# A change to a kernel

A Trainium2 kernel in Tile for eight cores. Each change is traced through the code before it is run; then its result is given, and at the end why.

## The inputs

From the reference program:

~~~python
kernel_name = 'mk_decoder_preln_d1_seqx_r4_25435a'
~~~

The reference program's inputs, by name, type and shape, before any split over the cores:

~~~text
x: bfloat16 [8, 512, 256]
ctx_1024: bfloat16 [8, 64, 256]
L0_attn_Wq: bfloat16 [256, 256]
L0_attn_bq: bfloat16 [256]
L0_attn_Wk: bfloat16 [256, 256]
L0_attn_bk: bfloat16 [256]
L0_attn_Wv: bfloat16 [256, 256]
L0_attn_bv: bfloat16 [256]
L0_attn_Wo: bfloat16 [256, 256]
L0_xattn_ln_gamma: bfloat16 [256]
L0_xattn_ln_beta: bfloat16 [256]
L0_xattn_w_q: bfloat16 [256, 1024]
L0_xattn_w_kv: bfloat16 [256, 2048]
L0_xattn_w_out: bfloat16 [1024, 256]
L0_xattn_b_out: bfloat16 [256]
L0_xattn_gate: bfloat16 [1]
L0_ffn_proj: bfloat16 [256, 16]
L0_ffn_C1: bfloat16 [16, 128]
L0_ffn_Win1: bfloat16 [257, 128]
L0_ffn_Wout1: bfloat16 [1024, 128]
L0_ffn_C2: bfloat16 [16, 128]
L0_ffn_Win2: bfloat16 [1025, 128]
L0_ffn_Wout2: bfloat16 [256, 128]
~~~

## The kernel

This version passes the check below. Parts that the changes do not touch are left out, as marked.

~~~python
import numpy as np
import ml_dtypes
import concourse.bass as bass
import concourse.tile as tile
from concourse import mybir
from concourse.kernels.custom_comms.mesh import tile_mesh_allgather_device
BF = mybir.dt.bfloat16
F32 = mybir.dt.float32
AF = mybir.ActivationFunctionType
OP = mybir.AluOpType
AX = mybir.AxisListType
def input_shard_spec():
    b = ("core_a", "core_b", "hbm")
    return {"x": (b, None, None), "ctx_1024": (b, None, None)}
def _consts():
    bf = ml_dtypes.bfloat16
    ident = np.eye(128, dtype=np.float32)
    blk = np.zeros((128, 8, 16), np.float32)
    for hp in range(8):
        blk[:64, hp, 2 * hp] = 1.0
        blk[64:, hp, 2 * hp + 1] = 1.0
    sel = np.zeros((128, 8, 128), np.float32)
# ... lines 23 to 28 left out
    invk = np.tile(1.0 / np.arange(1, 17, dtype=np.float32), (128, 1))
    kv = np.tile(np.arange(1, 17, dtype=np.float32), (128, 1))
# ... lines 31 to 35 left out
BOOST = (0.0, 0.0, 0.0, 0.0)
class _Op:
    __slots__ = ("alts", "deps", "rel", "prio", "end", "eng", "boost", "users", "left", "ready")
    def __init__(self, alts, deps, rel):
        self.alts, self.deps, self.rel = alts, deps, rel
        self.users = []
        for d in deps:
            d.users.append(self)
class _Plan:
    COLD = 8.0
    def __init__(self):
        self.ops, self.lw, self.rd = [], {}, {}
        self.boost = 0.0
    def op(self, eng, dur, fn, r=(), w=(), rel=0.0):
        return self.flex([(eng, dur, fn)], r, w, rel)
    def flex(self, alts, r=(), w=(), rel=0.0):
        deps = []
        for k in r:
            if k in self.lw:
                deps.append(self.lw[k])
        for k in w:
            deps.extend(self.rd.get(k, ()))
            if k in self.lw:
                deps.append(self.lw[k])
        o = _Op(alts, list({id(d): d for d in deps}.values()), rel)
        o.boost = self.boost
        for k in r:
            self.rd.setdefault(k, []).append(o)
        for k in w:
            self.lw[k] = o
            self.rd[k] = []
        self.ops.append(o)
        return o
    @staticmethod
    def lat(a, b):
        if a == b:
            return 0.0 if a == "PE" else 0.12
        return 0.2
# ... lines 74 to 108 left out
def kernel(tc, ins, outs):
    nc = tc.nc
    V, S, G, T, SP = nc.vector, nc.scalar, nc.gpsimd, nc.tensor, nc.sync
# ... lines 112 to 117 left out
    with ExitStack() as es:
        cp = es.enter_context(tc.tile_pool(name="const", bufs=1))
        wp = es.enter_context(tc.tile_pool(name="work", bufs=4))
        ps = es.enter_context(tc.tile_pool(name="ps", bufs=2, space=bass.MemoryType.PSUM))
        pools = [es.enter_context(tc.tile_pool(name=f"pm{k}", bufs=1, space=bass.MemoryType.PSUM)) for k in range(4)]
        def const(shape, dt, name):
            return cp.tile(shape, dt, name=name)
        def slot():
            return ps.tile([128, 1024], F32, name="slot")
        turn = [0]
        banks = [(1, 2, 3)]
        def misc(shape, dt=F32, k=None):
            if k is None:
                turn[0] += 1
                k = banks[0][turn[0] % len(banks[0])]
            return pools[k].tile(list(shape), dt, name=f"misc{k}")
# ... lines 134 to 157 left out
        def two(n):
            return ins[n].rearrange("(a p) e -> p a e", p=128)
        V.memset(rows[:], 0.0)
        V.memset(wqkT[:], 0.0)
# ... lines 162 to 167 left out
        S.dma_start(out=cb[:, 0:136], in_=cb_d[:, 0:136])
        SP.dma_start(out=x_sb[:, 2:4, :], in_=xv[:, 2:4, :])
        S.dma_start(out=wqk[:, 1], in_=two("L0_attn_Wk"))
        S.preload_act_table_set("natural_log_exp_and_others")
        SP.dma_start(out=rv[0:4, :, 0:16], in_=ins["L0_attn_bq"].rearrange("(g j d) -> g j d", g=4, j=4))
        SP.dma_start(out=rv[4:8, :, 0:16], in_=ins["L0_attn_bk"].rearrange("(g j d) -> g j d", g=4, j=4))
        SP.dma_start(out=wqk[:, 0], in_=two("L0_attn_Wq"))
        SP.dma_start(out=wv[:], in_=two("L0_attn_Wv"))
        G.dma_start(out=bvb[:], in_=ins["L0_attn_bv"][:].unsqueeze(0).broadcast_to([128, 256]))
        G.dma_start(out=cf[:], in_=cf_d[:, :])
        SP.dma_start(out=wo[:], in_=two("L0_attn_Wo"))
# ... lines 179 to 185 left out
        G.dma_start(out=rows2[0:2, :], in_=ins["L0_xattn_ln_gamma"].rearrange("(a p) -> a p", a=2))
        G.dma_start(out=rows2[2:4, :], in_=ins["L0_xattn_ln_beta"].rearrange("(a p) -> a p", a=2))
        G.dma_start(out=rows2[4:5, :], in_=ins["L0_ffn_Win1"][256:257, :])
        G.dma_start(out=rows2[5:6, :], in_=ins["L0_ffn_Win2"][1024:1025, :])
        G.dma_start(out=gb[:, 0:256], in_=ins["L0_xattn_b_out"][:].unsqueeze(0).broadcast_to([128, 256]))
        G.dma_start(out=gb[:, 256:257], in_=ins["L0_xattn_gate"][:].unsqueeze(0).broadcast_to([128, 1]))
        G.dma_start(out=cb[:, 136:], in_=cb_d[:, 136:])
        G.memset(qbd[2][:], 0.0)
# ... lines 194 to 202 left out
        blk = cb[:, 136:264].rearrange("p (a c) -> p a c", a=8)
        sel = cb[:, 264:].rearrange("p (a c) -> p a c", a=8)
        invk = cf[:, 0:16]
        kvec = cf[:, 16:32]
        m32 = cf[:, 32:64]
        _eps = {}
        def epsc(v):
            if v not in _eps:
                t = const([128, 1], F32, f"eps{len(_eps)}")
                V.memset(t[:], v)
                _eps[v] = t
            return _eps[v][:]
        for v in (1e-5, 1e-10, float(-np.log(2.0))):
            epsc(v)
        def stats(src, n, name, eps, scale=1.0, lnb=0.0):
            st = wp.tile([128, n, 6], F32, name=name + "st")
            mv = wp.tile([128, n, 2], F32, name=name + "mv")
            for i, s in enumerate(src):
                V.bn_stats(st[:, i, :], s)
                V.bn_aggr(mv[:, i, :], st[:, i, :])
            lr = wp.tile([128, n], F32, name=name + "lr")
            r = wp.tile([128, n], F32, name=name + "r")
            S.activation(lr[:], mv[:, :, 1], AF.Ln, bias=epsc(eps), scale=scale)
            S.activation(r[:], lr[:], AF.Exp, scale=-0.5, bias=lnb)
            return mv, r
        xnT = const([128, 2, 512], BF, "xnT")
        cols = const([128, 8], F32, "cols")
        ms = tc.manual_schedule(engines={mybir.EngineType.PE, mybir.EngineType.Activation, mybir.EngineType.DVE})
        ms.__enter__()
        def wTp(w, ec, k):
            p = misc([128, 256], BF, k=k)
            for fc in range(2):
                T.transpose(p[:, fc * 128 : fc * 128 + 128], wqk[:, w, fc, ec * 128 : ec * 128 + 128], ident)
            return p
        def wTc(w, ec, p):
            S.copy(wqkT[:, w, ec, :, 0:16], p.rearrange("p (h d) -> p h d", h=16))
        def xnp(h, mv0, r0):
            p = misc([128, 2, 256], BF, k=2 + h)
            for i in range(2):
                xn = wp.tile([128, 256], BF, name="xn", bufs=4)
                V.tensor_scalar(xn[:], x_sb[:, 2 * h + i, :], mv0[:, i, 0:1], r0[:, i : i + 1], op0=OP.subtract, op1=OP.mult)
                for ec in range(2):
                    T.transpose(p[:, ec, i * 128 : i * 128 + 128], xn[:, ec * 128 : ec * 128 + 128], ident)
            return p
# ... lines 247 to 263 left out
        pl = _Plan()
        op, flex = pl.op, pl.flex
        cell = {}
        def mm_bank(k, shape, dt=F32):
            def alloc():
                cell[("bank", k)] = misc(shape, dt, k=k)
                return cell[("bank", k)]
            return alloc, lambda: cell[("bank", k)]
        def bank(k):
            return ("bank", k)
        turn2 = [0]
        def nextbank():
            turn2[0] += 1
            return banks[0][turn2[0] % len(banks[0])]
        slots_n = [0]
        def new_slot():
            n = slots_n[0]
            slots_n[0] += 1
            return n
        def evac(dst, get, key_r, key_w, cv, ca):
            flex([("DVE", cv, lambda: V.tensor_copy(dst, get())), ("ACT", ca, lambda: S.copy(dst, get()))], r=[key_r], w=[key_w])
        QT = const([128, 4, 4, 128], BF, "QT")
        KT = const([128, 4, 512], BF, "KT")
        def kproj(g, eng):
            k = nextbank()
            al, get = mm_bank(k, [128, 512])
            def f():
                p = al()
                for ec in range(2):
                    T.matmul(p[:], lhsT=wqkT[:, 1, ec, 4 * g : 4 * g + 4, :].rearrange("p h d -> p (h d)"), rhs=xnT[:, ec, :], start=ec == 0, stop=ec == 1)
            op("PE", 0.53, f, w=[bank(k)])
            if eng == "ACT":
                op("ACT", 0.57, lambda: S.activation(KT[:, g, :], get()[:], AF.Identity, bias=cols[:, 4 + g : 5 + g]), r=[bank(k)], w=[("KT", g)])
            else:
                op("DVE", 0.66, lambda: V.tensor_scalar(KT[:, g, :], get()[:], cols[:, 4 + g : 5 + g], None, op0=OP.add), r=[bank(k)], w=[("KT", g)])
        def qproj(i):
            k = nextbank()
            al, get = mm_bank(k, [128, 512])
            def f():
                p = al()
                for g in range(4):
                    for ec in range(2):
                        T.matmul(p[:, g * 128 : g * 128 + 128], lhsT=wqkT[:, 0, ec, 4 * g : 4 * g + 4, :].rearrange("p h d -> p (h d)"), rhs=xnT[:, ec, i * 128 : i * 128 + 128], start=ec == 0, stop=ec == 1)
            op("PE", 0.53, f, w=[bank(k)])
            if i == 0:
                def f0():
                    for j in range(4):
                        V.tensor_scalar(qbd[0][32 * j : 32 * j + 32, 0, j, :], get()[32 * j : 32 * j + 32, 0:128], cols[32 * j : 32 * j + 32, 0:1], None, op0=OP.add)
                op("DVE", 0.78, f0, r=[bank(k)], w=[("qbd", 0, 0)])
            op("DVE", 0.6, lambda: V.tensor_tensor(QT[:, i], get()[:].rearrange("p (g q) -> p g q", g=4), cols[:, 0:4].unsqueeze(2).broadcast_to([128, 4, 128]), op=OP.add), r=[bank(k)], w=[("QT", i)])
            for ga, gb_ in ((1, 2), (2, 4)) if i == 0 else ((0, 1), (1, 2), (2, 4)):
                def fc(ga=ga, gb_=gb_):
                    for j in range(4):
                        G.tensor_copy(qbd[i % 3][32 * j : 32 * j + 32, ga:gb_, j, :], QT[32 * j : 32 * j + 32, i, ga:gb_, :])
                op("POOL", 0.92 if gb_ - ga == 1 else 1.35, fc, r=[("QT", i)], w=[("qbd", i % 3, g) for g in range(ga, gb_)], rel=5.0 if i == 0 else 8.0)
# ... lines 319 to 322 left out
        kproj(1, "DVE")
        def transp4(src, dst, key, rel=0.0):
            k = nextbank()
            al, get = mm_bank(k, [128, 2, 256], BF)
            def f():
                p = al()
                for ec in range(2):
                    for fc in range(2):
                        T.transpose(p[:, ec, fc * 128 : fc * 128 + 128], src[:, fc, ec * 128 : ec * 128 + 128], ident)
            op("PE", 0.27, f, w=[bank(k)], rel=rel)
            evac(dst, lambda: get()[:], bank(k), key, 0.33, 0.44)
        wvT = const([128, 2, 256], BF, "wvT")
        def vproj(kt):
            k = nextbank()
            al, get = mm_bank(k, [128, 256])
            def f():
                p = al()
                for ec in range(2):
                    T.matmul(p[:], lhsT=xnT[:, ec, kt * 128 : kt * 128 + 128], rhs=wvT[:, ec, :], start=ec == 0, stop=ec == 1)
            op("PE", 0.26, f, r=["wvT"], w=[bank(k)])
            op("DVE", 0.335, lambda: V.tensor_tensor(Vs[:, kt, :, 0:16], get().rearrange("p (h d) -> p h d", h=16), bvb.rearrange("p (h d) -> p h d", h=16), op=OP.add), r=[bank(k)], w=[("Vs", kt)])
        transp4(wv, wvT[:], "wvT")
        for kt in range(4):
# ... lines 346 to 348 left out
        qproj(1)
        atts = {}
        chk = const([128, 4, 16], F32, "chk")
        chkx = const([16, 4, 128], F32, "chkx")
        P16 = [const([128, 2, 4, 128], BF, f"P{u}") for u in range(16)]
        def sa(i):
            att = wp.tile([128, 256], BF, name="att", bufs=4)
            atts[i] = att
            al_o, get_o = mm_bank(i, [128, 16, 17])
            Ps = [P16[(8 * i + u) % 16] for u in range(8)]
            def s_step(u):
                g, kh = u // 2, u % 2
                n = new_slot()
                def f():
                    sl = slot()
                    cell[("slot", n)] = sl
                    for k2 in range(2):
                        kt = 2 * kh + k2
                        mk = 0 if (i == 0 and kt == 3) else 4 if (i == 3 and kt == 0) else None
                        T.matmul(sl[:, k2 * 512 : k2 * 512 + 512], lhsT=KT[:, g, kt * 128 : kt * 128 + 128], rhs=qbd[i % 3][:, g].rearrange("p j q -> p (j q)"), start=True, stop=mk is None)
                        if mk is not None:
                            q = 0 if mk == 0 else 127
                            T.matmul(sl[:, k2 * 512 : k2 * 512 + 512].rearrange("p (j q) -> p j q", j=4)[:, :, q : q + 1], lhsT=ident, rhs=mrow[:, mk : mk + 4], start=False, stop=True)
                op("PE", 0.55, f, r=[("KT", g), ("qbd", i % 3, g)], w=[("slot", n % 2), "slotorder"])
                op("ACT", 0.93, lambda: S.activation(Ps[u].rearrange("p a b c -> p (a b c)"), cell[("slot", n)][:], AF.Exp, scale=0.25), r=[("slot", n % 2)], w=[("P", (8 * i + u) % 16)])
            def pv(g, hs_):
                def f():
                    o = al_o() if (g == 0 and hs_[0] == 0) else get_o()
                    for j in hs_:
                        for kt in range(4):
                            T.matmul(o[:, 4 * g + j, :], lhsT=Ps[2 * g + kt // 2][:, kt % 2, j, :], rhs=Vs[:, kt, 4 * g + j, :], start=kt == 0, stop=kt == 3)
                op("PE", 0.21, f, r=[("P", (8 * i + 2 * g) % 16), ("P", (8 * i + 2 * g + 1) % 16)] + [("Vs", kt) for kt in range(4)], w=[bank(i)])
            for u in range(8):
                s_step(u)
            pl.boost = BOOST[i]
            for g in range(4):
                pv(g, (0, 1))
                pv(g, (2, 3))
            def fn():
                o = get_o()
                r = chk[:, i, :]
                V.reciprocal(r, o[:, :, 16])
                V.tensor_tensor(
                    att.rearrange("p (j d) -> p j d", j=16),
                    o[:, :, 0:16],
                    r.unsqueeze(2).broadcast_to([128, 16, 16]),
                    op=OP.mult,
                )
            op("DVE", 0.65, fn, r=[bank(i)], w=[("att", i)])
            pl.boost = 0.0
        def sa_safe(i):
            att = wp.tile([128, 256], BF, name="att", bufs=4)
# ... lines 401 to 404 left out
            for h in range(16):
# ... lines 406 to 412 left out
                m = wp.tile([128, 1], F32, name="fm")
                pq = wp.tile([128, 512], BF, name="fpq", bufs=2)
                pT = wp.tile([128, 4, 128], BF, name="fpT", bufs=2)
# ... lines 416 to 427 left out
        def xa_safe(x2T, pn):
# ... lines 429 to 432 left out
            m = wp.tile([128, 16], F32, name="fxm")
            d = wp.tile([128, 16], F32, name="fxd")
            xs = wp.tile([128, 16, 64], F32, name="fxs", bufs=1)
            pq = wp.tile([128, 1024], BF, name="fxq", bufs=1)
# ... lines 437 to 448 left out
        U = const([128, 8, 256], BF, "U")
# ... lines 450 to 454 left out
        cols2 = const([128, 6], F32, "cols2")
# ... lines 456 to 458 left out
        th = const([128, 1], F32, "th")
        def pre(shape, dt, dur, fmm, r=(), rel=0.0):
            k = nextbank()
            al, get = mm_bank(k, shape, dt)
            op("PE", dur, lambda: fmm(al()), r=list(r), w=[bank(k)], rel=rel)
            return k, get
        def precompute():
            def f(p):
                for ec in range(2):
                    T.transpose(p[:, ec, :], ctx[:, ec * 128 : ec * 128 + 128], ident[0:64, 0:64])
# ... lines 469 to 471 left out
                def f(p, w=w):
                    for hp in range(8):
                        for ec in range(2):
                            T.matmul(p[:, hp, :], lhsT=wkv[:, ec, w * 1024 + hp * 128 : w * 1024 + hp * 128 + 128], rhs=ctxT[:, ec, :], start=ec == 0, stop=ec == 1)
                k, get = pre([128, 8, 64], F32, 0.55, f, ["ctxT"], 3.5)
                for a in range(2):
                    op("DVE", 0.6, lambda a=a, w=w, get=get: V.tensor_copy(kvbd[64 * a : 64 * a + 64, w, :, 64 * a : 64 * a + 64], get()[64 * a : 64 * a + 64]), r=[bank(k)], w=[("kv", w, a)])
            for q in range(2):
                def f(p, q=q):
                    for h4 in range(4):
                        for ec in range(2):
                            hp = 4 * q + h4
                            T.transpose(p[:, h4, ec * 128 : ec * 128 + 128], wxq[:, ec, hp * 128 : hp * 128 + 128], ident)
                k, get = pre([128, 4, 256], BF, 0.53, f, rel=5.0)
                evac(wxqT[:, 4 * q : 4 * q + 4, :], lambda get=get: get()[:], bank(k), ("wxqT", q), 0.6, 0.95)
            transp4(wo, woT[:], "woT")
            def f(p):
                T.transpose(p[:], rows2[0:6, :], ident[0:6, 0:6])
            k, get = pre([128, 6], BF, 0.05, f, rel=8.5)
            op("DVE", 0.07, lambda get=get: V.tensor_copy(cols2[:], get()[:]), r=[bank(k)], w=["cols2"])
            for ec in range(2):
                for q in range(2):
                    def f(p, ec=ec, q=q):
                        for h4 in range(4):
                            hp = 4 * q + h4
                            T.matmul(p[:, h4, :], lhsT=wxqT[:, hp, ec * 128 : ec * 128 + 128], rhs=kvbd[:, 0, hp, :], start=True, stop=True)
                    k, get = pre([128, 4, 128], F32, 0.27, f, [("wxqT", q), ("kv", 0, 0), ("kv", 0, 1)])
                    evac(Gm[:, ec, q * 512 : q * 512 + 512], lambda get=get: get().rearrange("p a b -> p (a b)"), bank(k), ("Gm", ec, q), 0.6, 0.48)
            op("ACT", 0.1, lambda: S.activation(e2[:], gb[:, 256:257], AF.Exp, scale=2.0), w=["e2"], rel=10.5)
            def f():
                V.tensor_scalar(e2[:], e2[:], 1.0, None, op0=OP.add)
                V.reciprocal(e2[:], e2[:])
                V.tensor_scalar(th[:], e2[:], -2.0, 1.0, op0=OP.mult, op1=OP.add)
            op("DVE", 0.5, f, r=["e2"], w=["th"])
            op("POOL", 0.9, lambda: G.tensor_scalar(bt[:], gb[0:1, 0:256], th[0:1, :], None, op0=OP.mult), r=["th"], w=["bt"])
            for q in range(4):
                def f(p, q=q):
                    for h2 in range(2):
                        T.matmul(p[:, h2, :], lhsT=kvbd[:, 1, 2 * q + h2, :], rhs=wxo[:, 2 * q + h2, :], start=True, stop=True)
                k, get = pre([128, 2, 256], F32, 0.27, f, [("kv", 1, 0), ("kv", 1, 1)], 6.5)
                flex([
                    ("DVE", 0.66, lambda q=q, get=get: V.tensor_scalar(U[:, 2 * q : 2 * q + 2, :], get()[:], th[:], None, op0=OP.mult)),
                    ("ACT", 0.57, lambda q=q, get=get: S.activation(U[:, 2 * q : 2 * q + 2, :], get()[:], AF.Copy, scale=th[:])),
                ], r=[bank(k), "th"], w=[("U", q)])
            def f(p):
                for o8 in range(8):
                    T.transpose(p[:, o8, :], wout1[:, o8, :], ident)
            k, get = pre([128, 8, 128], BF, 0.53, f, rel=9.0)
            evac(wout1T[:], lambda get=get: get().rearrange("p a b -> p (a b)"), bank(k), "wout1T", 0.6, 0.95)
            def f(p):
                for o2 in range(2):
                    T.transpose(p[:, o2, :], wout2[:, o2, :], ident)
# ... lines 524 to 529 left out
        def xa(i, safe=False):
            att = atts[i]
            B = bank(i)
            actz1, actz2 = i == 3, i >= 2
            wt = lambda shape, dt, name: wp.tile(shape, dt, name=name)
# ... lines 535 to 539 left out
            x2 = wt([128, 256], F32, "x2")
            cur = {}
            def key(n):
                return (n, i)
            def new(shape, dt=F32):
                cur["p"] = misc(shape, dt, k=i)
                return cur["p"]
            def get():
                return cur["p"]
            def T2(src):
                def f():
                    p = new([128, 2, 128], BF)
                    for c in range(2):
                        T.transpose(p[:, c, :], src[:, c * 128 : c * 128 + 128], ident)
                return f
            def ev(dst, g, kr, kw, cv, ca):
                flex([("DVE", cv, lambda: V.tensor_copy(dst, g())), ("ACT", ca, lambda: S.copy(dst, g()))], r=[kr], w=[kw])
            def ln(name, eps, scale, actz):
                st = wt([128, 6], F32, name + "st")
                mv = wt([128, 2], F32, name + "mv")
                lr = wt([128, 1], F32, name + "lr")
                r = wt([128, 1], F32, name + "r")
                z = wt([128, 256], BF, name + "z")
                nmr = wt([128, 1], F32, name + "nmr")
                op("DVE", 0.33, lambda: V.bn_stats(st[:], get()[:]), r=[B], w=[key(name + "st")])
                op("DVE", 0.08, lambda: V.bn_aggr(mv[:], st[:]), r=[key(name + "st")], w=[key(name + "mv")])
                op("ACT", 0.19, lambda: S.activation(lr[:], mv[:, 1:2], AF.Ln, bias=epsc(eps), scale=scale), r=[key(name + "mv")], w=[key(name + "lr")])
                op("ACT", 0.1, lambda: S.activation(r[:], lr[:], AF.Exp, scale=-0.5), r=[key(name + "lr")], w=[key(name + "r")])
                if actz:
                    op("DVE", 0.07, lambda: V.tensor_scalar(nmr[:], mv[:, 0:1], r[:], -1.0, op0=OP.mult, op1=OP.mult), r=[key(name + "r")], w=[key(name + "nmr")])
                    op("ACT", 0.36, lambda: S.activation(z[:], get()[:], AF.Identity, bias=nmr[:], scale=r[:]), r=[B, key(name + "nmr")], w=[key(name + "z")])
                else:
                    op("DVE", 0.45, lambda: V.tensor_scalar(z[:], get()[:], mv[:, 0:1], r[:], op0=OP.subtract, op1=OP.mult), r=[B, key(name + "r")], w=[key(name + "z")])
                return z
            op("PE", 0.14, T2(att), r=[("att", i)], w=[B])
            ev(attT[:], lambda: get()[:], B, key("attT"), 0.2, 0.27)
            def x1_mm(y, start, stop):
                T.matmul(y[:], lhsT=ident, rhs=x_sb[:, i, :], start=start, stop=False)
                for fc in range(2):
                    T.matmul(y[:], lhsT=attT[:, fc, :], rhs=woT[:, fc, :], start=False, stop=stop and fc == 1)
            op("PE", 0.4, lambda: x1_mm(new([128, 256]), True, True), r=[key("attT"), "woT"], w=[B])
            z1_ = ln("l1", 1e-10, 1.0 + 1e-5, actz1)
            op("PE", 0.14, T2(z1_), r=[key("l1z")], w=[B])
            for ec in range(2):
                flex([
                    ("DVE", 0.25, lambda ec=ec: V.tensor_scalar(x2T[:, ec, :], get()[:, ec, :], cols2[:, ec : 1 + ec], cols2[:, 2 + ec : 3 + ec], op0=OP.mult, op1=OP.add)),
                    ("ACT", 0.27, lambda ec=ec: S.activation(x2T[:, ec, :], get()[:, ec, :], AF.Identity, bias=cols2[:, 2 + ec : 3 + ec], scale=cols2[:, ec : 1 + ec])),
                ], r=[B, "cols2"], w=[key(f"x2T{ec}")])
            n = 8 if i == 3 else 4
            if safe:
                op("PE", 9.0, lambda: xa_safe(x2T, pn), r=[key("x2T0"), key("x2T1")], w=[key(f"pn{h0}") for h0 in range(0, 8, n)])
            for h0 in () if safe else range(0, 8, n):
                sn = new_slot() if i == 3 else None
                K = [("slot", sn % 2), "slotorder"] if i == 3 else [B]
                def f(h0=h0):
                    s_ = cur["p"] = slot() if i == 3 else misc([128, 512], k=i)
                    for h4 in range(n):
                        hp = h0 + h4
                        for ec in range(2):
                            T.matmul(s_[:, h4 * 128 : h4 * 128 + 128], lhsT=Gm[:, ec, hp * 128 : hp * 128 + 128], rhs=x2T[:, ec, :], start=ec == 0, stop=ec == 1)
                op("PE", 0.135 * n, f, r=[key("x2T0"), key("x2T1")] + [("Gm", ec, q) for ec in range(2) for q in range(2)], w=K)
                op("ACT", 0.48 if n == 4 else 0.93, lambda h0=h0: S.activation(px[:, h0 : h0 + n, :].rearrange("p a b -> p (a b)"), get()[:], AF.Exp, scale=0.125), r=K[:1], w=[key(f"px{h0}")])
            pxk = [key(f"px{h0}") for h0 in range(0, 8, n)]
            def f():
                den = new([16, 128])
                for hp in range(8):
                    T.matmul(den[:], lhsT=blk[:, hp, :], rhs=px[:, hp, :], start=hp == 0, stop=hp == 7)
            if not safe:
                op("PE", 0.62, f, r=pxk, w=[B], rel=11.5)
                ld = wt([16, 128], F32, "ld")
                rT = wt([16, 128], BF, "rT")
                op("ACT", 0.16, lambda: S.activation(ld[:], get()[:], AF.Ln), r=[B], w=[key("ld")])
                op("DVE", 0.2, lambda: V.tensor_copy(chkx[:, i, :], get()[:]), r=[B], w=[key("chkx")])
                op("ACT", 0.2, lambda: S.activation(rT[:], ld[:], AF.Exp, scale=-1.0), r=[key("ld")], w=[key("rT")])
                for h0 in range(0, 8, n):
                    sn = new_slot() if i == 3 else None
                    K = [("slot", sn % 2), "slotorder"] if i == 3 else [B]
                    def f(h0=h0):
                        cur["p"] = (slot() if i == 3 else misc([128, 512], k=i)).rearrange("p (a b) -> p a b", b=128)
                        for h4 in range(n):
                            T.matmul(cur["p"][:, h4, :], lhsT=sel[0:16, h0 + h4, :], rhs=rT[:], start=True, stop=True)
                    op("PE", 0.085 * n, f, r=[key("rT")], w=K)
                    op("DVE", 0.61 if n == 4 else 1.14, lambda h0=h0: V.tensor_tensor(pn[:, h0 : h0 + n, :], px[:, h0 : h0 + n, :], get()[:], op=OP.mult), r=K[:1] + pxk, w=[key(f"pn{h0}")])
            def f():
                x2p = new([128, 256])
                x1_mm(x2p, True, False)
                T.matmul(x2p[:], lhsT=ones1[:], rhs=bt[:], start=False, stop=False)
                for hp in range(8):
                    T.matmul(x2p[:], lhsT=pn[:, hp, :], rhs=U[:, hp, :], start=False, stop=hp == 7)
            op("PE", 1.6, f, r=[key(f"pn{h0}") for h0 in range(0, 8, n)] + [key("attT"), "woT", "bt"] + [("U", q) for q in range(4)], w=[B])
            z2_ = ln("l2", 1e-5, 1.0, actz2)
            flex([("DVE", 0.33, lambda: V.tensor_copy(x2[:], get()[:])), ("ACT", 0.3, lambda: S.copy(x2[:], get()[:]))], r=[B], w=[key("x2")])
            op("PE", 0.14, T2(z2_), r=[key("l2z")], w=[B])
            ev(xfT[:], lambda: get()[:], B, key("xfT"), 0.2, 0.27)
            so = wt([128, 16], F32, "so")
            tmp = wt([128, 16], F32, "gtmp")
            zws = wt([128, 128], F32, "zws")
            zz = wt([128, 32], F32, "zz")
            zu = wt([128, 16], F32, "zu")
            cs = wt([128, 32], F32, "cs")
            mean = wt([128, 16], F32, "mean")
            t = wt([128, 16], F32, "gt")
            w = wt([128, 16], F32, "gw")
            dl = wt([128, 16], F32, "dl")
            dc = wt([128, 16], F32, "dc")
            cnt = wt([128, 1], F32, "cnt")
            sq = wt([128, 16], F32, "sq")
            tau = wt([128, 16], F32, "tau")
            ts = wt([128, 1], F32, "ts")
            ap = wt([128, 16], BF, "ap")
            aT = wt([16, 128], BF, "aT")
            z1 = wt([128, 128], BF, "z1")
            g2s = wt([128, 128], F32, "g2s")
            gst = wt([128, 6], F32, "gst")
            gmv = wt([128, 2], F32, "gmv")
            glr = wt([128, 1], F32, "glr")
            rh = wt([128, 1], F32, "grh")
            def f():
                gp = new([128, 512])
                for ec in range(2):
                    T.matmul(gp[:, 0:16], lhsT=xfT[:, ec, :], rhs=proj[:, ec, :], start=ec == 0, stop=ec == 1)
                for ec in range(2):
                    T.matmul(gp[:, 16:144], lhsT=win1[:, ec, :], rhs=xfT[:, ec, :], start=ec == 0, stop=ec == 1)
            op("PE", 0.2, f, r=[key("xfT")], w=[B])
            lg = lambda: get()[:, 0:16]
            def f():
                V.bn_stats(gst[:], lg())
                V.max(so[:, 0:8], lg())
                V.bn_aggr(gmv[:], gst[:])
            op("DVE", 0.25, f, r=[B], w=[key("gmv")])
            def f():
                V.match_replace(tmp[:], so[:, 0:8], lg(), -3.0e38)
                V.max(so[:, 8:16], tmp[:])
            op("DVE", 0.3, f, r=[B, key("gmv")], w=[key("so")])
            op("ACT", 0.19, lambda: S.activation(glr[:], gmv[:, 1:2], AF.Ln, bias=epsc(1e-5)), r=[key("gmv")], w=[key("glr")])
            op("ACT", 0.19, lambda: S.activation(rh[:], glr[:], AF.Exp, scale=-0.5, bias=epsc(float(-np.log(2.0)))), r=[key("glr")], w=[key("rh")])
            flex([
                ("DVE", 0.26, lambda: V.tensor_scalar(zws[:], get()[:, 16:144], cols2[:, 4:5], None, op0=OP.add)),
                ("ACT", 0.27, lambda: S.activation(zws[:], get()[:, 16:144], AF.Identity, bias=cols2[:, 4:5])),
            ], r=[B, "cols2"], w=[key("zws")])
            def f():
                V.tensor_scalar(zz[:, 0:16], so[:], so[:, 0:1], rh[:], op0=OP.subtract, op1=OP.mult)
                V.tensor_scalar(zu[:], lg(), so[:, 0:1], rh[:], op0=OP.subtract, op1=OP.mult)
                V.tensor_tensor(zz[:, 16:32], zz[:, 0:16], zz[:, 0:16], op=OP.mult)
            op("DVE", 0.5, f, r=[B, key("so"), key("rh")], w=[key("zz"), key("zu")])
            op("DVE", 0.12, lambda: V.tensor_tensor_scan(cs[:], m32, zz[:], 0.0, op0=OP.mult, op1=OP.add), r=[key("zz")], w=[key("cs")])
            op("DVE", 0.085, lambda: V.tensor_tensor(mean[:], cs[:, 0:16], invk, op=OP.mult), r=[key("cs")], w=[key("mean")])
            def f():
                V.tensor_tensor(t[:], cs[:, 0:16], mean[:], op=OP.mult)
                V.tensor_tensor(w[:], mean[:], zz[:, 0:16], op=OP.subtract)
                V.scalar_tensor_tensor(t[:], t[:], 1.0, cs[:, 16:32], op0=OP.add, op1=OP.subtract)
                V.tensor_tensor(w[:], w[:], w[:], op=OP.mult)
                V.scalar_tensor_tensor(dl[:], t[:], 0.0, invk, op0=OP.max, op1=OP.mult)
            op("DVE", 0.48, f, r=[key("cs"), key("mean"), key("zz")], w=[key("dl")])
            op("DVE", 0.08, lambda: V.tensor_scalar(dc[:], dl[:], 1e-18, None, op0=OP.max), r=[key("dl")], w=[key("dc")])
            op("DVE", 0.085, lambda: V.scalar_tensor_tensor(t[:], w[:], 0.0, dl[:], op0=OP.add, op1=OP.is_le, accum_out=cnt[:]), r=[key("dl")], w=[key("cnt")])
            op("ACT", 0.11, lambda: S.activation(dc[:], dc[:], AF.Ln), r=[key("dc")], w=[key("dc2")])
            op("ACT", 0.11, lambda: S.activation(sq[:], dc[:], AF.Exp, scale=0.5), r=[key("dc2")], w=[key("sq")])
            def f():
                V.tensor_tensor(tau[:], mean[:], sq[:], op=OP.subtract)
                V.scalar_tensor_tensor(w[:], kvec, cnt[:], tau[:], op0=OP.is_equal, op1=OP.mult, accum_out=ts[:])
                V.tensor_scalar(zu[:], zu[:], ts[:], 0.0, op0=OP.subtract, op1=OP.max)
                V.tensor_tensor(ap[:], zu[:], zu[:], op=OP.mult)
            op("DVE", 0.8, f, r=[key("sq"), key("cnt"), key("mean"), key("zu")], w=[key("ap")])
            pt = lambda: get()[:, 400:464].bitcast(BF)[0:16, :]
            op("PE", 0.08, lambda: T.transpose(pt(), ap[:], ident), r=[key("ap")], w=[B])
            ev(aT[:], pt, B, key("aT"), 0.13, 0.25)
            def f():
                for k in range(2):
                    T.matmul(get()[:, 144 + 128 * k : 272 + 128 * k], lhsT=c12[:, k, :], rhs=aT[:], start=True, stop=True)
            op("PE", 0.16, f, r=[key("aT")], w=[B])
            op("DVE", 0.2, lambda: V.tensor_tensor(z1[:], get()[:, 144:272], zws[:], op=OP.mult), r=[B, key("zws")], w=[key("z1")])
            ev(g2s[:], lambda: get()[:, 272:400], B, key("g2s"), 0.2, 0.27)
            res[i] = (x2, z1, g2s)
        def ffn(i):
            x2, z1, g2s = res[i]
            key = lambda n: (n, i)
            hs = wp.tile([128, 8, 128], BF, name="hs")
            hk = []
            if i == 2:
                parts = [(0, 4, 0), (4, 8, 1)]
            else:
                parts = [(0, 8, None)]
            hc = {}
            for a, b, bk in parts:
                sn = new_slot() if bk is None else None
                K = [bank(bk)] if bk is not None else [("slot", sn % 2), "slotorder"]
                def f(a=a, b=b, bk=bk):
                    h = hc[a] = slot() if bk is None else misc([128, 512], k=bk)
                    for oc in range(a, b):
                        T.matmul(h[:, (oc - a) * 128 : (oc - a) * 128 + 128], lhsT=wout1T[:, oc * 128 : oc * 128 + 128], rhs=z1[:], start=True, stop=True)
                op("PE", 0.07 * (b - a), f, r=[key("z1"), "wout1T"], w=K)
                op("ACT", 0.93 if b - a == 8 else 0.48, lambda a=a, b=b: S.activation(hs[:, a:b, :].rearrange("p a b -> p (a b)"), hc[a][:], AF.Gelu), r=[K[0], "gelutab"], w=[key(f"hs{a}")])
                hk.append(key(f"hs{a}"))
            c = {}
            def f():
                c["z"] = misc([128, 128], k=i)
                for oc in range(8):
                    T.matmul(c["z"][:], lhsT=win2[:, oc, :], rhs=hs[:, oc, :], start=oc == 0, stop=oc == 7)
            z2 = wp.tile([128, 128], BF, name="z2")
            op("PE", 0.55, f, r=hk, w=[bank(i)])
            op("DVE", 0.26, lambda: V.scalar_tensor_tensor(z2[:], c["z"][:], cols2[:, 5:6], g2s[:], op0=OP.add, op1=OP.mult), r=[bank(i), key("g2s"), "cols2"], w=[key("z2")])
            def f():
                c["o"] = misc([128, 256], k=i)
                T.matmul(c["o"][:], lhsT=z2[:], rhs=wout2T[:], start=True, stop=True)
            op("PE", 0.14, f, r=[key("z2"), "wout2T"], w=[bank(i)])
            op("DVE", 0.34, lambda: V.tensor_tensor(mine3[:, 0:256] if i == 3 else mine[:, i, :], c["o"][:], x2[:], op=OP.add), r=[bank(i), key("x2")], w=[key("mine")])
        sa(0)
        banks[0] = (2, 3)
        precompute()
        qproj(2)
# ... lines 751 to 753 left out
        for i in range(4):
            pl.boost = BOOST[i]
            xa(i)
        pl.boost = 0.0
        I32 = mybir.dt.int32
        bits = lambda v: int(np.float32(v).view(np.int32))
        red = const([128, 2], F32, "red")
        flag = const([1, 1], I32, "flag")
        badf = const([128, 2], BF, "badf")
        ones_c = const([128, 1], BF, "ones_c")
        def out_of_range(E, dst, src, tmp, lo, hi):
            v = src.bitcast(I32)
            E.tensor_reduce(tmp[:, 0:1], v, axis=AX.X, op=OP.min)
            E.tensor_reduce(tmp[:, 1:2], v, axis=AX.X, op=OP.max)
            E.tensor_scalar(dst[:, 0:1], tmp[:, 0:1], float(bits(lo)), None, op0=OP.is_lt)
            E.tensor_scalar(dst[:, 1:2], tmp[:, 1:2], float(bits(hi)), dst[:, 0:1], op0=OP.is_gt, op1=OP.max)
        V.memset(ones_c[:], 1.0)
        op("DVE", 0.5, lambda: out_of_range(V, badf[:, 0:2], chk.rearrange("p a b -> p (a b)"), red, 1e-30, 1e25), r=[("att", i) for i in range(4)], w=["badS"])
        badm = [const([16, 512], BF, f"badm{k}") for k in range(2)]
        def badx():
            v = chkx.rearrange("p a b -> p (a b)").bitcast(I32)
            G.tensor_scalar(badm[0][:], v, float(bits(1e-15)), None, op0=OP.is_lt)
            G.tensor_scalar(badm[1][:], v, float(bits(1e15)), None, op0=OP.is_gt)
            G.tensor_tensor(badm[0][:], badm[0][:], badm[1][:], op=OP.add)
            G.tensor_tensor(badm[0][:, 0:256], badm[0][:, 0:256], badm[0][:, 256:512], op=OP.add)
            G.tensor_tensor(badm[0][:, 0:128], badm[0][:, 0:128], badm[0][:, 128:256], op=OP.add)
        op("POOL", 4.0, badx, r=[("chkx", i) for i in range(4)], w=["badX"])
        def flag_mm():
            fp = cell["flag"] = misc([128, 256], F32, k=3)
            T.matmul(fp[0:1, 0:128], lhsT=ones_c[0:16, :], rhs=badm[0][:, 0:128], start=True, stop=True)
            T.matmul(fp[0:1, 128:129], lhsT=badf[:, 1:2], rhs=ones_c[:], start=True, stop=True)
        op("PE", 0.1, flag_mm, r=["badS", "badX"], w=[bank(3)])
        op("DVE", 0.1, lambda: V.tensor_reduce(mine3[0:1, 256:257], cell["flag"][0:1, 0:129], axis=AX.X, op=OP.max), r=[bank(3)], w=["flag"])
        op("ACT", 1.29, lambda: S.preload_act_table_set("gelu_and_others"), r=[("sq", i) for i in range(4)] + [("rT", i) for i in range(4)], w=["gelutab"])
        for i in (0, 1, 3, 2):
            ffn(i)
        pl.run()
        ms.__exit__(None, None, None)
        every = const([128, 3, 8, 256], BF, "every")
        every3 = const([128, 8, 258], BF, "every3")
        def gather():
            dst = [every[:, 0], every[:, 1], every[:, 2], every3[:]]
            src = [mine[:, 0], mine[:, 1], mine[:, 2], mine3[:]]
            with tc.collective(replica_groups=[list(range(8))], shared_outs=dst, sems=4) as cc:
                for i in range(4):
                    cc.remote_dma_broadcast_einops(dst[i], src[i], remote_sem=cc.sems[i], repeat="R p f -> S p R f")
                for i in range(4):
                    cc.wait_inc(cc.sems[i], 16, acquire=[dst[i]])
            for i in range(4):
                ov = out[:, i * 128 : i * 128 + 128, :].rearrange("r p e -> p r e")
                SP.dma_start(out=ov[:, 0:4], in_=dst[i][:, 0:4, 0:256])
                SP.dma_start(out=ov[:, 4:8], in_=dst[i][:, 4:8, 0:256])
        gather()
        V.tensor_reduce(flag[:], every3[0:1, :, 256], axis=AX.X, op=OP.max)
        unsafe = nc.values_load(flag[0:1, 0:1], min_val=0, max_val=128)
        with tc.If(unsafe > 0):
            pl = _Plan()
            op, flex = pl.op, pl.flex
            for i in range(4):
                sa_safe(i)
            for i in range(4):
                xa(i, True)
            for i in range(4):
                ffn(i)
            pl.run()
            gather()
~~~

## The check

Each version is built for the chip and then run in the instruction-level simulator with its race detector on. The run must end, and the outputs must be finite and agree with the reference within bounds. A version can fail by a data race, a semaphore race, a deadlock, NaN or inf, wrong values, a read of memory that it has not written, or a refusal by the build. The simulator fills memory that was never written with NaN and refuses most reads of bytes that still belong to an earlier tile. Tile gives a tile its slot at its first write; tiles of one tag take their slots in the order in which the code first writes them, while other ready work may be reordered; a deadlock over slots is found when the kernel is built.

## Change 1, to the kernel above

~~~diff
--- before.py
+++ after.py
@@ -168,7 +168,7 @@
         S.dma_start(out=cb[:, 0:136], in_=cb_d[:, 0:136])
         SP.dma_start(out=x_sb[:, 2:4, :], in_=xv[:, 2:4, :])
         S.dma_start(out=wqk[:, 1], in_=two("L0_attn_Wk"))
-        S.preload_act_table_set("natural_log_exp_and_others")
+        S.preload_act_table_set("exp_and_others")
         SP.dma_start(out=rv[0:4, :, 0:16], in_=ins["L0_attn_bq"].rearrange("(g j d) -> g j d", g=4, j=4))
         SP.dma_start(out=rv[4:8, :, 0:16], in_=ins["L0_attn_bk"].rearrange("(g j d) -> g j d", g=4, j=4))
         SP.dma_start(out=wqk[:, 0], in_=two("L0_attn_Wq"))
@@ -205,25 +205,14 @@
         invk = cf[:, 0:16]
         kvec = cf[:, 16:32]
         m32 = cf[:, 32:64]
-        _eps = {}
-        def epsc(v):
-            if v not in _eps:
-                t = const([128, 1], F32, f"eps{len(_eps)}")
-                V.memset(t[:], v)
-                _eps[v] = t
-            return _eps[v][:]
-        for v in (1e-5, 1e-10, float(-np.log(2.0))):
-            epsc(v)
-        def stats(src, n, name, eps, scale=1.0, lnb=0.0):
+        def stats(src, n, name, eps):
             st = wp.tile([128, n, 6], F32, name=name + "st")
             mv = wp.tile([128, n, 2], F32, name=name + "mv")
             for i, s in enumerate(src):
                 V.bn_stats(st[:, i, :], s)
                 V.bn_aggr(mv[:, i, :], st[:, i, :])
-            lr = wp.tile([128, n], F32, name=name + "lr")
             r = wp.tile([128, n], F32, name=name + "r")
-            S.activation(lr[:], mv[:, :, 1], AF.Ln, bias=epsc(eps), scale=scale)
-            S.activation(r[:], lr[:], AF.Exp, scale=-0.5, bias=lnb)
+            G.tensor_scalar(r[:], mv[:, :, 1], eps, -0.5, op0=OP.add, op1=OP.pow)
             return mv, r
         xnT = const([128, 2, 512], BF, "xnT")
         cols = const([128, 8], F32, "cols")
@@ -349,7 +338,7 @@
         qproj(1)
         atts = {}
         chk = const([128, 4, 16], F32, "chk")
-        chkx = const([16, 4, 128], F32, "chkx")
+        rTs = const([16, 4, 128], BF, "rTs")
         P16 = [const([128, 2, 4, 128], BF, f"P{u}") for u in range(16)]
         def sa(i):
             att = wp.tile([128, 256], BF, name="att", bufs=4)
@@ -488,7 +477,7 @@
             def f(p):
                 T.transpose(p[:], rows2[0:6, :], ident[0:6, 0:6])
             k, get = pre([128, 6], BF, 0.05, f, rel=8.5)
-            op("DVE", 0.07, lambda get=get: V.tensor_copy(cols2[:], get()[:]), r=[bank(k)], w=["cols2"])
+            op("DVE", 0.07, lambda get=get: (V.tensor_copy(cols2[:], get()[:]), V.tensor_scalar(cols2[:, 0:2], cols2[:, 0:2], float((1.0 + 1e-5) ** -0.5), None, op0=OP.mult)), r=[bank(k)], w=["cols2"])
             for ec in range(2):
                 for q in range(2):
                     def f(p, ec=ec, q=q):
@@ -554,17 +543,15 @@
                 return f
             def ev(dst, g, kr, kw, cv, ca):
                 flex([("DVE", cv, lambda: V.tensor_copy(dst, g())), ("ACT", ca, lambda: S.copy(dst, g()))], r=[kr], w=[kw])
-            def ln(name, eps, scale, actz):
+            def ln(name, eps, actz):
                 st = wt([128, 6], F32, name + "st")
                 mv = wt([128, 2], F32, name + "mv")
-                lr = wt([128, 1], F32, name + "lr")
                 r = wt([128, 1], F32, name + "r")
                 z = wt([128, 256], BF, name + "z")
                 nmr = wt([128, 1], F32, name + "nmr")
                 op("DVE", 0.33, lambda: V.bn_stats(st[:], get()[:]), r=[B], w=[key(name + "st")])
                 op("DVE", 0.08, lambda: V.bn_aggr(mv[:], st[:]), r=[key(name + "st")], w=[key(name + "mv")])
-                op("ACT", 0.19, lambda: S.activation(lr[:], mv[:, 1:2], AF.Ln, bias=epsc(eps), scale=scale), r=[key(name + "mv")], w=[key(name + "lr")])
-                op("ACT", 0.1, lambda: S.activation(r[:], lr[:], AF.Exp, scale=-0.5), r=[key(name + "lr")], w=[key(name + "r")])
+                op("POOL", 0.15, lambda: G.tensor_scalar(r[:], mv[:, 1:2], eps, -0.5, op0=OP.add, op1=OP.pow), r=[key(name + "mv")], w=[key(name + "r")])
                 if actz:
                     op("DVE", 0.07, lambda: V.tensor_scalar(nmr[:], mv[:, 0:1], r[:], -1.0, op0=OP.mult, op1=OP.mult), r=[key(name + "r")], w=[key(name + "nmr")])
                     op("ACT", 0.36, lambda: S.activation(z[:], get()[:], AF.Identity, bias=nmr[:], scale=r[:]), r=[B, key(name + "nmr")], w=[key(name + "z")])
@@ -578,7 +565,7 @@
                 for fc in range(2):
                     T.matmul(y[:], lhsT=attT[:, fc, :], rhs=woT[:, fc, :], start=False, stop=stop and fc == 1)
             op("PE", 0.4, lambda: x1_mm(new([128, 256]), True, True), r=[key("attT"), "woT"], w=[B])
-            z1_ = ln("l1", 1e-10, 1.0 + 1e-5, actz1)
+            z1_ = ln("l1", 1e-10 / (1.0 + 1e-5), actz1)
             op("PE", 0.14, T2(z1_), r=[key("l1z")], w=[B])
             for ec in range(2):
                 flex([
@@ -606,18 +593,15 @@
                     T.matmul(den[:], lhsT=blk[:, hp, :], rhs=px[:, hp, :], start=hp == 0, stop=hp == 7)
             if not safe:
                 op("PE", 0.62, f, r=pxk, w=[B], rel=11.5)
-                ld = wt([16, 128], F32, "ld")
-                rT = wt([16, 128], BF, "rT")
-                op("ACT", 0.16, lambda: S.activation(ld[:], get()[:], AF.Ln), r=[B], w=[key("ld")])
-                op("DVE", 0.2, lambda: V.tensor_copy(chkx[:, i, :], get()[:]), r=[B], w=[key("chkx")])
-                op("ACT", 0.2, lambda: S.activation(rT[:], ld[:], AF.Exp, scale=-1.0), r=[key("ld")], w=[key("rT")])
+                rT = rTs[:, i, :]
+                op("DVE", 0.2, lambda: V.reciprocal(rT, get()[:]), r=[B], w=[key("rT")])
                 for h0 in range(0, 8, n):
                     sn = new_slot() if i == 3 else None
                     K = [("slot", sn % 2), "slotorder"] if i == 3 else [B]
                     def f(h0=h0):
                         cur["p"] = (slot() if i == 3 else misc([128, 512], k=i)).rearrange("p (a b) -> p a b", b=128)
                         for h4 in range(n):
-                            T.matmul(cur["p"][:, h4, :], lhsT=sel[0:16, h0 + h4, :], rhs=rT[:], start=True, stop=True)
+                            T.matmul(cur["p"][:, h4, :], lhsT=sel[0:16, h0 + h4, :], rhs=rT, start=True, stop=True)
                     op("PE", 0.085 * n, f, r=[key("rT")], w=K)
                     op("DVE", 0.61 if n == 4 else 1.14, lambda h0=h0: V.tensor_tensor(pn[:, h0 : h0 + n, :], px[:, h0 : h0 + n, :], get()[:], op=OP.mult), r=K[:1] + pxk, w=[key(f"pn{h0}")])
             def f():
@@ -627,7 +611,7 @@
                 for hp in range(8):
                     T.matmul(x2p[:], lhsT=pn[:, hp, :], rhs=U[:, hp, :], start=False, stop=hp == 7)
             op("PE", 1.6, f, r=[key(f"pn{h0}") for h0 in range(0, 8, n)] + [key("attT"), "woT", "bt"] + [("U", q) for q in range(4)], w=[B])
-            z2_ = ln("l2", 1e-5, 1.0, actz2)
+            z2_ = ln("l2", 1e-5, actz2)
             flex([("DVE", 0.33, lambda: V.tensor_copy(x2[:], get()[:])), ("ACT", 0.3, lambda: S.copy(x2[:], get()[:]))], r=[B], w=[key("x2")])
             op("PE", 0.14, T2(z2_), r=[key("l2z")], w=[B])
             ev(xfT[:], lambda: get()[:], B, key("xfT"), 0.2, 0.27)
@@ -641,7 +625,6 @@
             t = wt([128, 16], F32, "gt")
             w = wt([128, 16], F32, "gw")
             dl = wt([128, 16], F32, "dl")
-            dc = wt([128, 16], F32, "dc")
             cnt = wt([128, 1], F32, "cnt")
             sq = wt([128, 16], F32, "sq")
             tau = wt([128, 16], F32, "tau")
@@ -652,7 +635,6 @@
             g2s = wt([128, 128], F32, "g2s")
             gst = wt([128, 6], F32, "gst")
             gmv = wt([128, 2], F32, "gmv")
-            glr = wt([128, 1], F32, "glr")
             rh = wt([128, 1], F32, "grh")
             def f():
                 gp = new([128, 512])
@@ -671,8 +653,7 @@
                 V.match_replace(tmp[:], so[:, 0:8], lg(), -3.0e38)
                 V.max(so[:, 8:16], tmp[:])
             op("DVE", 0.3, f, r=[B, key("gmv")], w=[key("so")])
-            op("ACT", 0.19, lambda: S.activation(glr[:], gmv[:, 1:2], AF.Ln, bias=epsc(1e-5)), r=[key("gmv")], w=[key("glr")])
-            op("ACT", 0.19, lambda: S.activation(rh[:], glr[:], AF.Exp, scale=-0.5, bias=epsc(float(-np.log(2.0)))), r=[key("glr")], w=[key("rh")])
+            op("POOL", 0.15, lambda: G.tensor_scalar(rh[:], gmv[:, 1:2], 1e-5, -0.5, op0=OP.add, op1=OP.pow), r=[key("gmv")], w=[key("rh")])
             flex([
                 ("DVE", 0.26, lambda: V.tensor_scalar(zws[:], get()[:, 16:144], cols2[:, 4:5], None, op0=OP.add)),
                 ("ACT", 0.27, lambda: S.activation(zws[:], get()[:, 16:144], AF.Identity, bias=cols2[:, 4:5])),
@@ -687,19 +668,17 @@
             def f():
                 V.tensor_tensor(t[:], cs[:, 0:16], mean[:], op=OP.mult)
                 V.tensor_tensor(w[:], mean[:], zz[:, 0:16], op=OP.subtract)
-                V.scalar_tensor_tensor(t[:], t[:], 1.0, cs[:, 16:32], op0=OP.add, op1=OP.subtract)
+                V.scalar_tensor_tensor(t[:], t[:], 4.0, cs[:, 16:32], op0=OP.add, op1=OP.subtract)
                 V.tensor_tensor(w[:], w[:], w[:], op=OP.mult)
                 V.scalar_tensor_tensor(dl[:], t[:], 0.0, invk, op0=OP.max, op1=OP.mult)
             op("DVE", 0.48, f, r=[key("cs"), key("mean"), key("zz")], w=[key("dl")])
-            op("DVE", 0.08, lambda: V.tensor_scalar(dc[:], dl[:], 1e-18, None, op0=OP.max), r=[key("dl")], w=[key("dc")])
             op("DVE", 0.085, lambda: V.scalar_tensor_tensor(t[:], w[:], 0.0, dl[:], op0=OP.add, op1=OP.is_le, accum_out=cnt[:]), r=[key("dl")], w=[key("cnt")])
-            op("ACT", 0.11, lambda: S.activation(dc[:], dc[:], AF.Ln), r=[key("dc")], w=[key("dc2")])
-            op("ACT", 0.11, lambda: S.activation(sq[:], dc[:], AF.Exp, scale=0.5), r=[key("dc2")], w=[key("sq")])
+            op("POOL", 0.15, lambda: G.tensor_scalar(sq[:], dl[:], 0.0, 0.5, op0=OP.max, op1=OP.pow), r=[key("dl")], w=[key("sq")])
             def f():
                 V.tensor_tensor(tau[:], mean[:], sq[:], op=OP.subtract)
                 V.scalar_tensor_tensor(w[:], kvec, cnt[:], tau[:], op0=OP.is_equal, op1=OP.mult, accum_out=ts[:])
                 V.tensor_scalar(zu[:], zu[:], ts[:], 0.0, op0=OP.subtract, op1=OP.max)
-                V.tensor_tensor(ap[:], zu[:], zu[:], op=OP.mult)
+                V.scalar_tensor_tensor(ap[:], zu[:], 0.25, zu[:], op0=OP.mult, op1=OP.mult)
             op("DVE", 0.8, f, r=[key("sq"), key("cnt"), key("mean"), key("zu")], w=[key("ap")])
             pt = lambda: get()[:, 400:464].bitcast(BF)[0:16, :]
             op("PE", 0.08, lambda: T.transpose(pt(), ap[:], ident), r=[key("ap")], w=[B])
@@ -711,6 +690,7 @@
             op("DVE", 0.2, lambda: V.tensor_tensor(z1[:], get()[:, 144:272], zws[:], op=OP.mult), r=[B, key("zws")], w=[key("z1")])
             ev(g2s[:], lambda: get()[:, 272:400], B, key("g2s"), 0.2, 0.27)
             res[i] = (x2, z1, g2s)
+        mops = {}
         def ffn(i):
             x2, z1, g2s = res[i]
             key = lambda n: (n, i)
@@ -744,6 +724,7 @@
                 T.matmul(c["o"][:], lhsT=z2[:], rhs=wout2T[:], start=True, stop=True)
             op("PE", 0.14, f, r=[key("z2"), "wout2T"], w=[bank(i)])
             op("DVE", 0.34, lambda: V.tensor_tensor(mine3[:, 0:256] if i == 3 else mine[:, i, :], c["o"][:], x2[:], op=OP.add), r=[bank(i), key("x2")], w=[key("mine")])
+            mops[i] = pl.ops[-1]
         sa(0)
         banks[0] = (2, 3)
         precompute()
@@ -771,35 +752,36 @@
         op("DVE", 0.5, lambda: out_of_range(V, badf[:, 0:2], chk.rearrange("p a b -> p (a b)"), red, 1e-30, 1e25), r=[("att", i) for i in range(4)], w=["badS"])
         badm = [const([16, 512], BF, f"badm{k}") for k in range(2)]
         def badx():
-            v = chkx.rearrange("p a b -> p (a b)").bitcast(I32)
-            G.tensor_scalar(badm[0][:], v, float(bits(1e-15)), None, op0=OP.is_lt)
-            G.tensor_scalar(badm[1][:], v, float(bits(1e15)), None, op0=OP.is_gt)
+            v = rTs.rearrange("p a b -> p (a b)").bitcast(mybir.dt.int16)
+            G.tensor_scalar(badm[0][:], v, float(bits(1e-15) >> 16), None, op0=OP.is_lt)
+            G.tensor_scalar(badm[1][:], v, float(bits(1e15) >> 16), None, op0=OP.is_gt)
             G.tensor_tensor(badm[0][:], badm[0][:], badm[1][:], op=OP.add)
             G.tensor_tensor(badm[0][:, 0:256], badm[0][:, 0:256], badm[0][:, 256:512], op=OP.add)
             G.tensor_tensor(badm[0][:, 0:128], badm[0][:, 0:128], badm[0][:, 128:256], op=OP.add)
-        op("POOL", 4.0, badx, r=[("chkx", i) for i in range(4)], w=["badX"])
+        op("POOL", 4.0, badx, r=[("rT", i) for i in range(4)], w=["badX"])
         def flag_mm():
             fp = cell["flag"] = misc([128, 256], F32, k=3)
             T.matmul(fp[0:1, 0:128], lhsT=ones_c[0:16, :], rhs=badm[0][:, 0:128], start=True, stop=True)
             T.matmul(fp[0:1, 128:129], lhsT=badf[:, 1:2], rhs=ones_c[:], start=True, stop=True)
         op("PE", 0.1, flag_mm, r=["badS", "badX"], w=[bank(3)])
         op("DVE", 0.1, lambda: V.tensor_reduce(mine3[0:1, 256:257], cell["flag"][0:1, 0:129], axis=AX.X, op=OP.max), r=[bank(3)], w=["flag"])
-        op("ACT", 1.29, lambda: S.preload_act_table_set("gelu_and_others"), r=[("sq", i) for i in range(4)] + [("rT", i) for i in range(4)], w=["gelutab"])
-        for i in (0, 1, 3, 2):
+        op("ACT", 1.29, lambda: S.preload_act_table_set("gelu_and_others"), r=[("px0", i) for i in range(4)] + [("px4", i) for i in range(3)], w=["gelutab"])
+        for i in range(4):
             ffn(i)
         pl.run()
         ms.__exit__(None, None, None)
+        order = sorted(range(4), key=lambda i: mops[i].end)
         every = const([128, 3, 8, 256], BF, "every")
         every3 = const([128, 8, 258], BF, "every3")
         def gather():
             dst = [every[:, 0], every[:, 1], every[:, 2], every3[:]]
             src = [mine[:, 0], mine[:, 1], mine[:, 2], mine3[:]]
             with tc.collective(replica_groups=[list(range(8))], shared_outs=dst, sems=4) as cc:
-                for i in range(4):
+                for i in order:
                     cc.remote_dma_broadcast_einops(dst[i], src[i], remote_sem=cc.sems[i], repeat="R p f -> S p R f")
-                for i in range(4):
+                for i in order:
                     cc.wait_inc(cc.sems[i], 16, acquire=[dst[i]])
-            for i in range(4):
+            for i in order:
                 ov = out[:, i * 128 : i * 128 + 128, :].rearrange("r p e -> p r e")
                 SP.dma_start(out=ov[:, 0:4], in_=dst[i][:, 0:4, 0:256])
                 SP.dma_start(out=ov[:, 4:8], in_=dst[i][:, 4:8, 0:256])
~~~

### Trace

1. Hunks in order.
 - ACT preload names `exp_and_others`.
 - `epsc` and its tiles go; `stats` computes `r` on GpSimd with `pow`.
 - `chkx` [16,4,128] F32 becomes `rTs` [16,4,128] BF.
 - `cols2[:, 0:2]` gets an in-place scale.
 - `ln` loses `lr` and takes `r` from POOL; the l1 and l2 calls change.
 - `ld`, `rT` and the `chkx` copy become one DVE reciprocal into `rTs[:, i, :]`.
 - `dc` and `glr` go; `rh` and `sq` come from POOL; constants 4.0 and 0.25 appear.
 - `mops` records the last op of each `ffn`.
 - `badx` reads `rTs` as int16; `gelutab` gets new reads; `ffn` order is 0..3.
 - `gather` loops over `order`.

2. Does any printed use of a removed name remain? `epsc` was called in `stats`, `ln`, `glr` and `rh`, all replaced. `dc` was used in three ops, all deleted; `ld` and `glr` likewise. The reads of `chkx` in `badx` are replaced. Calls of `stats` sit in lines left out, so their arguments are not visible; the bodies of `sa_safe` and `xa_safe` are partly left out too.

3. Are the new POOL operands legal? `mv[:, 1:2]`, `mv[:, :, 1]`, `gmv[:, 1:2]` and `dl` are `wp` tiles, hence SBUF, and so are `r`, `rh`, `sq`. The Trainium skill's PSUM page bars GpSimd from PSUM; none of these touch it. Scalars are immediates and shapes match: [128,n], [128,1], [128,16]. The skill does not list which ALU operations GpSimd takes, so `pow` there is a residual risk.

4. The l1 scale. Before: r = ((1+1e-5)·var + 1e-10)^-0.5. That factors as (1+1e-5)^-0.5 · (var + 1e-10/(1+1e-5))^-0.5. The second factor is the new `eps`; the first goes into `cols2[:, 0:2]`. Rows 0:2 of `rows2` are gamma and 2:4 beta, and x2T uses `cols2[:, ec:1+ec]` as multiplier and `2+ec` as addend. Only gamma is scaled, once, inside the op that writes key "cols2", so readers follow both instructions. For l2, scale 1.0 and 1e-5 carry over directly.

5. The entmax scaling. The old `rh` carried exp(-ln 2) = 0.5; the new one does not, so zz, zu, cs[:,0:16] and mean double, and cs[:,16:32] quadruples. `t` = cs·mean + 4 − cs2 is four times the old 1 + cs·mean − cs2. `dl` is four times, `w` = (mean−z)² four times, so `is_le` counts the same. sq = (4·dl_old)^0.5 doubles, tau doubles, and zu after the relu doubles. ap = 0.25·zu·zu restores the old value. `dl` comes from max with 0 times positive `invk`, so the root is never of a negative; at zero it gives 0 where the floor gave 1e-9, which is negligible.

6. Order of the POOL chain. `rh` reads ("gmv", i), written by the DVE op ending in `bn_aggr`. `zz` reads ("rh", i). `sq` reads ("dl", i); the tau op reads ("sq", i) and ("cnt", i). Each key keeps its name, so plan edges exist, and Tile adds the semaphores between POOL and DVE. Consecutive Pool instructions here work on matching partitions with inputs from DVE, so the cross-core warning does not apply; `badx` chains within the same partitions too.

7. Can the POOL work close a cycle with the fixed orders of PE, ACT and DVE? Each POOL op depends only on earlier keys. The `wp` tags such as l1r, l2r, grh, sq have 4 buffers and first trips i=0..3 take one each, so no slot wait occurs in the first plan. The second plan, inside the If, follows the release of those. The line `wp = ... bufs=4` closes this.

8. The reciprocal. `den` is [16,128] F32 in bank i; the DVE reads one PSUM input and writes bf16 to SBUF, partitions 0..15. The narrow-write rule concerns PSUM outputs only. The matmul takes `rhs=rT`, [16,128] bf16, against `sel[0:16, ...]` bf16. Is `get()` still `den` when the reciprocal runs? For i=0, `cur["p"]` changes at the next selector op, which reads ("rT", 0). For i=3 the selector writes a slot rather than B, but it too reads ("rT", 3), so the lambda runs first. This closes on `r=[key("rT")]`.

9. `badx` thresholds. 1e-15 is 0x26901D7D, so the bound is 0x2690 = 9872; 1e15 is 0x58635FA9, so 0x5863 = 22627. A den near 64 gives 1/64 = 0x3C80 = 15488, between them. Inf is 0x7F80, flagged; negatives are below 9872, flagged. The view is [16,512] as the `badm` tiles are. All four slices are written before: `r=[("rT", i) ...]`. No false flag follows.

10. `gelutab`. The reads are ("px0", 0..3) and ("px4", 0..2). Trips i<3 use n=4, so px0 and px4; i=3 uses n=8, so px0 only. All keys exist. Could an Exp follow the Gelu load? Self-attention Exps precede att and so px. `e2` is an ancestor of px too: `th` reads it, the U evacuations read `th`, and `qproj(2)` takes one of their banks after them; its rel is 10.5. Should an Exp land later, the Trainium skill's ScalarE page says a compiler pass places a load before every activation that needs one, so it would cost time, not values. Identity and Copy are described there as filler in every set.

11. The `ffn` order. ffn(2) now precedes ffn(3), still after 0 and 1, whose banks 0 and 1 it takes: `w=K` waits for the readers of `c["o"]`. ffn(0), ffn(1), ffn(3) keep the same slot sequence, as ffn(2) calls no `new_slot`. flag_mm's bank 3 is read by the DVE reduce before ffn(3) writes it.

12. `order`. `mops[i] = pl.ops[-1]` is the DVE op writing `mine`. `end` is a slot of `_Op`; the body of `run` that sets it is left out. The order is taken after the first `pl.run()`, holds four distinct indices, and is one program for all cores. Each i keeps `cc.sems[i]`, `dst[i]` and its 16, so sends and waits still pair.

13. Weighing. No printed line gives a fault: the scalings cancel, key edges cover each moved read, and semaphores pair. The riskiest new access is `rTs` viewed as int16 by GpSimd, closed by `r=[("rT", i) for i in range(4)]`. Remaining doubt lies in `pow` on GpSimd and the unseen callers of `stats`. The forecast is a pass.

Verdict before the run: it passes the check (chance of passing: 86 in 100).

### Result

The version was refused by the build.

~~~text
AssertionError: tensor_scalar on nc.gpsimd: op0=add and op1=pow must each be one of bypass, add, subtract, mult, max, min, is_equal, is_gt, is_ge, is_le, is_lt, the Pool engine's TENSOR_SCALAR op set (neuron-cc: NCC_IXCG966 "Instruction engine check failed (Pool)"; a bit-vector op pair is a Vector-engine-only form there, NCC_IBIR766). not_equal and the bit-vector ops run on nc.vector.tensor_scalar; divide, pow, mod and abs_max on neither engine's tensor_scalar
~~~

## Why change 1 failed

Another version passed the same check. Against the failing version (the hunks that bear on the fault; 2 others are left out):

~~~diff
--- before.py
+++ after.py
@@ -205,14 +205,31 @@
         invk = cf[:, 0:16]
         kvec = cf[:, 16:32]
         m32 = cf[:, 32:64]
-        def stats(src, n, name, eps):
+        _eps = {}
+        def epsc(v):
+            if v not in _eps:
+                t = const([128, 1], F32, f"eps{len(_eps)}")
+                V.memset(t[:], v)
+                _eps[v] = t
+            return _eps[v][:]
+        epsc(1e-5)
+        mhalf = const([128, 1], F32, "mhalf")
+        half = const([128, 1], F32, "half")
+        V.memset(mhalf[:], -0.5)
+        V.memset(half[:], 0.5)
+        def rsqrt(dst, var, eps):
+            G.tensor_scalar(dst, var, eps, None, op0=OP.add)
+            G.tensor_tensor(dst, dst, mhalf[:], op=OP.pow)
+        def stats(src, n, name, eps, scale=1.0, lnb=0.0):
             st = wp.tile([128, n, 6], F32, name=name + "st")
             mv = wp.tile([128, n, 2], F32, name=name + "mv")
             for i, s in enumerate(src):
                 V.bn_stats(st[:, i, :], s)
                 V.bn_aggr(mv[:, i, :], st[:, i, :])
+            lr = wp.tile([128, n], F32, name=name + "lr")
             r = wp.tile([128, n], F32, name=name + "r")
-            G.tensor_scalar(r[:], mv[:, :, 1], eps, -0.5, op0=OP.add, op1=OP.pow)
+            S.activation(lr[:], mv[:, :, 1], AF.Ln, bias=epsc(eps), scale=scale)
+            S.activation(r[:], lr[:], AF.Exp, scale=-0.5, bias=lnb)
             return mv, r
         xnT = const([128, 2, 512], BF, "xnT")
         cols = const([128, 8], F32, "cols")
@@ -551,7 +568,7 @@
                 nmr = wt([128, 1], F32, name + "nmr")
                 op("DVE", 0.33, lambda: V.bn_stats(st[:], get()[:]), r=[B], w=[key(name + "st")])
                 op("DVE", 0.08, lambda: V.bn_aggr(mv[:], st[:]), r=[key(name + "st")], w=[key(name + "mv")])
-                op("POOL", 0.15, lambda: G.tensor_scalar(r[:], mv[:, 1:2], eps, -0.5, op0=OP.add, op1=OP.pow), r=[key(name + "mv")], w=[key(name + "r")])
+                op("POOL", 0.35, lambda: rsqrt(r[:], mv[:, 1:2], eps), r=[key(name + "mv")], w=[key(name + "r")])
                 if actz:
                     op("DVE", 0.07, lambda: V.tensor_scalar(nmr[:], mv[:, 0:1], r[:], -1.0, op0=OP.mult, op1=OP.mult), r=[key(name + "r")], w=[key(name + "nmr")])
                     op("ACT", 0.36, lambda: S.activation(z[:], get()[:], AF.Identity, bias=nmr[:], scale=r[:]), r=[B, key(name + "nmr")], w=[key(name + "z")])
@@ -653,7 +673,7 @@
                 V.match_replace(tmp[:], so[:, 0:8], lg(), -3.0e38)
                 V.max(so[:, 8:16], tmp[:])
             op("DVE", 0.3, f, r=[B, key("gmv")], w=[key("so")])
-            op("POOL", 0.15, lambda: G.tensor_scalar(rh[:], gmv[:, 1:2], 1e-5, -0.5, op0=OP.add, op1=OP.pow), r=[key("gmv")], w=[key("rh")])
+            op("POOL", 0.35, lambda: rsqrt(rh[:], gmv[:, 1:2], 1e-5), r=[key("gmv")], w=[key("rh")])
             flex([
                 ("DVE", 0.26, lambda: V.tensor_scalar(zws[:], get()[:, 16:144], cols2[:, 4:5], None, op0=OP.add)),
                 ("ACT", 0.27, lambda: S.activation(zws[:], get()[:, 16:144], AF.Identity, bias=cols2[:, 4:5])),
@@ -673,7 +693,7 @@
                 V.scalar_tensor_tensor(dl[:], t[:], 0.0, invk, op0=OP.max, op1=OP.mult)
             op("DVE", 0.48, f, r=[key("cs"), key("mean"), key("zz")], w=[key("dl")])
             op("DVE", 0.085, lambda: V.scalar_tensor_tensor(t[:], w[:], 0.0, dl[:], op0=OP.add, op1=OP.is_le, accum_out=cnt[:]), r=[key("dl")], w=[key("cnt")])
-            op("POOL", 0.15, lambda: G.tensor_scalar(sq[:], dl[:], 0.0, 0.5, op0=OP.max, op1=OP.pow), r=[key("dl")], w=[key("sq")])
+            op("POOL", 0.2, lambda: G.tensor_tensor(sq[:], dl[:], half[:].broadcast_to([128, 16]), op=OP.pow), r=[key("dl")], w=[key("sq")])
             def f():
                 V.tensor_tensor(tau[:], mean[:], sq[:], op=OP.subtract)
                 V.scalar_tensor_tensor(w[:], kvec, cnt[:], tau[:], op0=OP.is_equal, op1=OP.mult, accum_out=ts[:])
~~~

The rule comes from the message: on `nc.gpsimd`, both operations of a `tensor_scalar` must belong to a fixed Pool set, `pow` is outside it, and neither engine's `tensor_scalar` takes `pow`.

The change wrote four such calls. Three pair `op0=OP.add, op1=OP.pow`: `r[:]` in `stats`, `r[:]` in `ln` and `rh[:]`. The fourth, `sq[:]`, pairs `max` with `pow`. The message says `add` and `pow`, so it names one of the first three. The one in `stats` is likely: it issues its instruction when called, while the other two are lambdas in the plan. The calls of `stats` are not printed. Each of the four breaks the same rule.

The repair cures all four. `stats` returns to `AF.Ln` and `AF.Exp`. `ln` and `rh` call `rsqrt`, which does a lone `add` in `G.tensor_scalar`, then `G.tensor_tensor(dst, dst, mhalf[:], op=OP.pow)`. `sq` becomes a `tensor_tensor` with `half`. The passing run shows that the builder accepts `pow` in a Pool `tensor_tensor`. Dropping the `max` with 0 in `sq` loses nothing, since `dl` is already clamped at 0 and multiplied by the positive `invk`. The build refuses the failing version, so no program exists.

The trace in hindsight. Step 3 went wrong. It checked memory, shapes and immediates, then wrote "The skill does not list which ALU operations GpSimd takes, so `pow` there is a residual risk" and moved on. It left open whether a `tensor_scalar` on that engine takes `pow`, and the forecast went on as if it did.

The printed code gave the warning. The earlier kernel's printed `G.tensor_scalar` calls use only `is_lt`, `is_gt` and `mult`. No printed line of it uses `pow` at all: every printed square root and reciprocal square root goes through `AF.Ln` and `AF.Exp` on ScalarE. Four new calls therefore rested on an operation with no support in the printed lines, a far larger risk than the int16 view that step 13 ranked first.

Steps 5 and 6 followed values and order of `sq` and `rh` correctly, but both presupposed instructions that can be built. The scaling algebra survives in the passing version: 4.0 and 0.25 stay, and `rsqrt` still omits the factor 0.5.

To carry over. When a change moves a root or reciprocal root from ScalarE tables to a Pool `tensor_scalar`, check each of `op0` and `op1` against the operations that instruction takes on that engine. By the message `pow` is in neither engine's `tensor_scalar`, while the passing version builds it as a Pool `tensor_tensor`.
